# A change to a kernel

A Trainium2 kernel in raw Bass. Each change is traced through the code before it is run; then its result is given, and at the end why.

## The inputs

From the reference program:

~~~python
kernel_name = 'mk_perceiver_d2_seqx_r8_75a08e'
~~~

The reference program's inputs, by name, type and shape:

~~~text
x: float32 [8, 32, 256]
ctx_2048: float32 [8, 512, 256]
mask_BxS2_bk0: bool [8, 512]
L0_xattn_ln_w: float32 [256]
L0_xattn_ln_b: float32 [256]
L0_xattn_wq: float32 [2048, 256]
L0_xattn_wq_scale: float32 []
L0_xattn_q_in_scale: float32 [256]
L0_xattn_wqx: float32 [2048, 256]
L0_xattn_wqx_scale: float32 []
L0_xattn_qx_in_scale: float32 [256]
L0_xattn_wk: float32 [1024, 256]
L0_xattn_wk_scale: float32 []
L0_xattn_k_in_scale: float32 [256]
L0_xattn_wv: float32 [1024, 256]
L0_xattn_wv_scale: float32 []
L0_xattn_v_in_scale: float32 [256]
L0_xattn_w_kv_x: float32 [2048, 256]
L0_xattn_qln_w: float32 [128]
L0_xattn_qln_b: float32 [128]
L0_xattn_kln_w: float32 [128]
L0_xattn_kln_b: float32 [128]
L0_xattn_qxln_w: float32 [128]
L0_xattn_qxln_b: float32 [128]
L0_xattn_kxln_w: float32 [128]
L0_xattn_kxln_b: float32 [128]
L0_xattn_wproj: float32 [256, 4096]
L0_xattn_proj_w_scale: float32 []
L0_xattn_proj_in_scale: float32 []
L0_xattn_proj_smooth: float32 [4096]
L0_attn_Wxproj: float32 [129, 256]
L0_attn_Winproj: float32 [64, 256]
L0_attn_Woutproj: float32 [256, 64]
L0_attn_conv_w: float32 [256, 1, 4]
L0_attn_conv_b: float32 [256]
L0_attn_A_log: float32 [64]
L0_attn_D: float32 [256]
L0_ffn_Wr: float32 [256, 8]
L0_ffn_Wg: float32 [8, 256, 256]
L0_ffn_Wu: float32 [8, 256, 256]
L0_ffn_Wd: float32 [8, 256, 256]
L1_attn_Wq: float32 [256, 256]
L1_attn_Wk: float32 [256, 64]
L1_attn_Wv: float32 [256, 64]
L1_attn_Wo: float32 [256, 256]
L1_ffn_lut: float32 [16]
L1_ffn_gate_idx: int32 [688, 256]
L1_ffn_up_idx: int32 [688, 256]
L1_ffn_down_idx: int32 [256, 688]
~~~

## The kernel

This version passes the check below. Parts that the changes do not touch are left out, as marked.

~~~python
from contextlib import ExitStack
import concourse.bass as bass
from concourse import mybir
fp32 = mybir.dt.float32
fp32r = mybir.dt.float32r
bf16 = mybir.dt.bfloat16
u16 = mybir.dt.uint16
u8 = mybir.dt.uint8
i32 = mybir.dt.int32
ALU = mybir.AluOpType
ACT = mybir.ActivationFunctionType
AX = mybir.AxisListType.X
DS = bass.DynSlice
B, S, C, NK = 8, 32, 256, 512
T = B * S
TT, CT, KT = T // 128, C // 128, NK // 128
G, HPG, D = 8, 2, 128
NH = G * HPG
NCH = 6
VARIANT = [0, 0, 1, 3, 3, 2]
SCALED = [0, 1, 3, 2]
EPS = 1e-5
# ... lines 23 to 26 left out
LUTN = 16
NLUT = 3 * CT * IPAD
FP8_MAX = 448.0
ROUND = 1.5 * 2.0 ** 20
FP8_MIN_NORMAL = 2.0 ** -6
COL, _n = {}, 0
# ... lines 33 to 36 left out
    COL[_name] = slice(_n, _n + _w)
    _n += _w
NVEC = _n
CONST, _n = {}, 0
for _name, _w in [("ident", 128), ("ones", 128), ("center", 128), ("mixed", S), ("cos", S), ("sin", S), ("iota", LUTN)]:
    CONST[_name] = slice(_n, _n + _w)
    _n += _w
# ... lines 44 to 50 stand in the diff
    ("ctx_hi0", CT * NK, FRONT, LOOP), ("beta", NH * T, FRONT, LAST), ("A_hi", CT * NK, FRONT, LAST),
    ("sq", 512, FRONT, LAST), ("qfront", 1024, FRONT, LAST),
    ("gu_a", 2 * 2 * CT * C, LAST, TAIL, "wkT"), ("gu_b", 2 * 2 * CT * C, LAST, TAIL, "wkc"),
# ... lines 54 to 71 left out
def place():
    at, done = {}, []
    for name, words, first, last, *over in WORDS:
# ... lines 75 to 79 left out
                break
            spot = max(spot, q)
# ... lines 82 to 88 stand in the diff
         ("mix4", 4, "act")]
RING_AT, RING_OWNER = {}, []
for _name, _w, _who in RING:
    RING_AT[_name] = len(RING_OWNER)
    RING_OWNER += [_who] * _w
def reads(who, upto):
    return RING_OWNER[:upto].count(who)
ZORDER = [0, 1, 2, 3, 4]
def build(nc, io, out):
    ctx = ExitStack()
    with ctx:
# ... lines 100 to 111 left out
        PS = ctx.enter_context(nc.psum_tensor("PS", [128, 4096], fp32))
        def sem(name):
            return ctx.enter_context(nc.semaphore(name))
        def buf(name, *dims, skip=0, dtype=fp32):
            n = 1
            for d in dims:
                n *= d
            wide = {fp32: 1, fp32r: 1, i32: 1, bf16: 2, u8: 4}[dtype]
            v = tensors[name, dtype if dtype == fp32r else fp32][:, skip:skip + -(-n // wide)]
            if dtype not in (fp32, fp32r):
                v = v.bitcast(dtype)
            if len(dims) == 2:
                return v.rearrange("p (a b) -> p a b", a=dims[0])
            if len(dims) == 3:
                return v.rearrange("p (a b c) -> p a b c", a=dims[0], b=dims[1])
            return v
        def bank(n, *dims):
            v = PS[:, n * 512:(n + 1) * 512]
            if len(dims) == 2:
                return v[:, 0:dims[0] * dims[1]].rearrange("p (a b) -> p a b", a=dims[0])
            if len(dims) == 3:
                return v[:, 0:dims[0] * dims[1] * dims[2]].rearrange("p (a b c) -> p a b c", a=dims[0], b=dims[1])
            return v
        consts, vec = buf("consts", NCONST), buf("vec", NVEC)
        def const(name):
            return consts[:, CONST[name]]
        def col(name, i=0):
            return vec[:, COL[name].start + i:COL[name].start + i + 1]
        ident, ones = const("ident"), const("ones")
        _at = [0]
        def small(*dims):
            n = 1
            for d in dims:
                n *= d
            v = buf("small", *dims, skip=_at[0])
            _at[0] += n
            return v
# ... lines 149 to 154 stand in the diff
        mcol, mbeta, mshift, offset = small(4), small(4), small(4), small(B, 4)
        lut_gap = small(LUTN // 2)
        pscale = small(1)
        negA = small(1)
        nbias = small(NH)
        logit, eq, cand = small(TT, NE), small(TT, NE), small(TT, NE)
        oh = [small(TT, NE), small(TT, NE)]
        top, best, gate2, prob = small(2, TT), small(2, TT), small(2, TT), small(2, TT)
# ... lines 163 to 169 stand in the diff
        ld_chunk = [sem("ld_chunk0"), sem("ld_chunk1")]
        ld_wpc, ld_wpx = sem("ld_wpc"), sem("ld_wpx")
        ld_idx = [sem("ld_idx0"), sem("ld_idx1"), sem("ld_idx2")]
# ... lines 173 to 179 stand in the diff
        ctx_hi_ready, ctx_split, A_hi_ready, A_split = (sem(n) for n in ("ctx_hi_ready", "ctx_split", "A_hi_ready",
                                                                         "A_split"))
        z_act, deviations, y_core = (sem(n) for n in ("z_act", "deviations", "y_core"))
        xs_ready, wk_centered, bk_ready = sem("xs_ready"), sem("wk_centered"), sem("bk_ready")
        proj_full, proj_read = sem("proj_full"), sem("proj_read")
        z_ready = sem("z_ready")
        ring_full = sem("ring_full")
        ring_read = {"act": sem("ring_read_act"), "dve": sem("ring_read_dve")}
        shifted_core, exp_core, weights_core = (sem(n) for n in ("shifted_core", "exp_core", "weights_core"))
        core_full, core_added = sem("core_full"), sem("core_added")
        eps_ready, loop_over = sem("eps_ready"), sem("loop_over")
        ld_ctxT, ld_ctx = [sem("ld_ctxT0"), sem("ld_ctxT1")], [sem("ld_ctx0"), sem("ld_ctx1")]
        kx_full, sq_ready, krstd_ready, krs_ready, beta_turned = (sem(n) for n in ("kx_full", "sq_ready", "krstd_ready",
                                                                                   "krs_ready", "beta_turned"))
        st_full, scaled, sum_read, mxf_ready, tr_full, m_ready, mb_full = (sem(n) for n in (
            "st_full", "scaled", "sum_read", "mxf_ready", "tr_full", "m_ready", "mb_full"))
        shifted, p_ready, psum_ready, sum_full, r_ready, pctx, px_ready = (sem(n) for n in (
            "shifted", "p_ready", "psum_ready", "sum_full", "r_ready", "pctx", "px_ready"))
# ... lines 198 to 203 stand in the diff
            def __call__(self, ins):
                ins.then_inc(self.s, 1)
# ... lines 206 to 213 left out
        def newton(dve, step, r, r0, v, t):
            step(nc.vector.tensor_tensor(t, r0, r0, ALU.mult))
            step(nc.vector.scalar_tensor_tensor(t, t, -0.5, v, ALU.mult, ALU.mult))
            step(nc.vector.scalar_tensor_tensor(r, t, 1.5, r0, ALU.add, ALU.mult))
        def stats(dve, step, n, srcs, k):
            for i, src in enumerate(srcs):
                last = nc.vector.bn_stats(st[:, i, :], src)
            step(last)
            for i in range(n):
                last = nc.vector.bn_aggr(mv[:, i, :], st[:, i, :])
            last.then_inc(ln_var, 1)
            dve.wait_ge(ln_var, k + 1)
            step(nc.vector.tensor_scalar(var[:, 0:n], mv[:, 0:n, 1], EPS, None, ALU.add))
            dve.wait_ge(ln_rstd, k + 1)
            newton(dve, step, rs[:, 0:n], rs0[:, 0:n], var[:, 0:n], nt[:, 0:n])
        def act_rstd(act, step, n, k, src=None, scale=1.0):
# ... lines 230 to 241 stand in the diff
        y_q, e_q, m_q = (buf("qtmp", 512, skip=256 * i, dtype=bf16) for i in range(3))
        t_q = buf("qtmp", 512, skip=768)
        def round_fp8(step, n, dst):
            step(nc.vector.tensor_scalar(m_bf[:, 0:n].bitcast(u16), y_bf[:, 0:n].bitcast(u16), 0x7F80, None,
                                         ALU.bitwise_and))
            step(nc.vector.tensor_scalar(m_bf[:, 0:n], m_bf[:, 0:n], FP8_MIN_NORMAL, ROUND, ALU.max, ALU.mult))
# ... lines 248 to 261 stand in the diff
        y_all = [buf("wch", 8, T, skip=2048 + 1024 * n, dtype=bf16) for n in range(2)]
        bk = wide[:, 0:32]
        catc = buf("catc", NH, T)
        assert at["A_last"] == at["A_first"] + NH * C
        A = buf("A", B, CT, NH * S)
        beta = buf("beta", 4, T)
        ctxT = [buf("ctxT_ring", CT, NK), buf("ctxT_ring", CT, NK, skip=CT * NK)]
# ... lines 269 to 284 left out
        ctx_hi = [buf("ctx_hi0", CT, NK, dtype=fp32r), buf("ctx_hi1", CT, NK, dtype=fp32r)]
# ... lines 286 to 292 left out
        def keep_clock(n, nb):
            for _ in range(n):
                nc.tensor.matmul(bank(nb), busy[:, 0:128], busy, start=True, stop=True)
        def loop_pe(pe, turn, mix_core, scores_core):
            def step(b, k, pair=None, prev=True, more=True, late_pair=None):
                scores(b, k)
                if prev:
                    mix(b - 1, 1 - k, 0)
                maxima(b)
                if prev:
                    mix(b - 1, 1 - k, 1)
                    total(b - 1)
                spread(b)
                if pair is not None:
                    values(pair, 0)
                    values(pair, 1)
                if late_pair is not None:
                    keys(b + 1, 1 - k, range(2))
                    values(late_pair, 0)
                    values(late_pair, 1)
                    keys(b + 1, 1 - k, range(2, KT))
                elif more:
                    keys(b + 1, 1 - k)
# ... lines 316 to 402 left out
            def values(p, hf):
# ... lines 404 to 408 left out
                for g in range(4 * hf, 4 * hf + 4):
                    for c in range(CT):
                        last = nc.tensor.matmul(bank(3 if hf else 7)[:, (g % 4) * 128:(g % 4 + 1) * 128],
                                                wvT[:, c, g * D:(g + 1) * D], px[:, c, 2 * g:2 * g + 2, :],
# ... lines 413 to 419 stand in the diff
            mix_core(3)
# ... lines 421 to 485 left out
            def step(b, k, prev=True, more=True, next_context=True):
                if more:
                    split_A(act, b + 1)
                if b:
                    for m in range(3):
                        leaf(act, b - 1, m)
                if prev:
                    inverse(b - 1)
                if next_context:
                    split_context(b + 2, k)
                if more:
                    for t in range(KT):
                        squares(b + 1, 1 - k, t)
                    key_rstd(b + 1, 1 - k)
                exponentials(b, k)
# ... lines 501 to 534 left out
        def leaf(act, k, m):
# ... lines 536 to 541 left out
            nc.scalar.activation(lutt[:, m, :], low_bit[:, m, :], ACT.Identity, scale=lut_gap[:, k:k + 1],
                                 bias=col("lut", 2 * k)).then_inc(lut_leaf, 1)
# ... lines 544 to 566 left out
        def loop_dve(dve, self_step, quantize_core):
# ... lines 568 to 588 left out
            def step(b, k, pair=None, next_context=True, late_pair=None):
                score_tiles(b, k)
                lo_of_A(dve, b + 1)
                sums(b - 1, 1 - k)
                maxima(b)
                term(dve, b - 1, 0)
                shift(b, k)
                normalise(b - 1, 1 - k)
                if pair is not None:
                    read_values(pair, 0)
                    quantize_values(pair, 0)
                if next_context:
                    lo_of_context(dve, b + 2, k)
                if b == 4:
                    split_weights()
                term(dve, b - 1, 1)
                if pair is not None:
                    read_values(pair, 1)
                    quantize_values(pair, 1)
                term(dve, b - 1, 2)
                if late_pair is not None:
                    for hf in range(2):
                        read_values(late_pair, hf)
                        quantize_values(late_pair, hf)
                key_scale(b + 1, 1 - k)
# ... lines 614 to 665 left out
            def normalise(b, k):
                dve.wait_ge(r_ready, b + 1)
                nc.vector.scalar_tensor_tensor(nm, bank(2), -1.0, R, ALU.mult, ALU.mult).then_inc(sum_read, 1)
                dve.wait_ge(sum_read, b + 1)
                self_step(nc.vector.scalar_tensor_tensor(R, nm, 2.0, R, ALU.add, ALU.mult))
                dve.wait_ge(pctx, 2 * b + 2)
                if k == 0 and not (isinstance(b, int) and b == 0):
                    dve.wait_ge(v_full, b)
                for c in range(CT):
                    nc.vector.tensor_tensor(px[:, c, :, k * S:(k + 1) * S], bank(5 + c, NH, S),
                                            R.rearrange("p (a q) -> p a q", a=NH), ALU.mult).then_inc(px_ready, 1)
            def read_values(p, hf):
                dve.wait_ge(v_full, 2 * p + hf + 1)
                src = bank(3 if hf else 7, 8, 64)
# ... lines 680 to 682 left out
            def quantize_values(p, hf):
                heads = slice(8 * hf, 8 * hf + 8)
                dve.wait_ge(v_read, 2 * p + hf + 2)
                self_step(nc.vector.tensor_scalar(y_q, y_q, FP8_MAX, -FP8_MAX, ALU.min, ALU.max))
                dst = catx[:, heads, DS(2 * S * p, 2 * S)]
# ... lines 688 to 734 left out
            for hf in range(2):
                heads = slice(8 * hf, 8 * hf + 8)
# ... lines 737 to 795 left out
        first_ready, x_ready, turned, hT_ready, diag_d, hpad_zero = (sem(n) for n in (
# ... lines 797 to 810 left out
        ITEMS = [(e, (0, 1)) for e in range(NE - 2)] + [(e, (j,)) for j in range(TT) for e in (NE - 2, NE - 1)]
# ... lines 812 to 818 left out
        SCORED, PROBED, READ, KEYED, ASKED, VALUED = (6, 7), (0, 1), (2, 3), (6, 1), (7, 2), (0, 3)
# ... lines 820 to 855 left out
        def tail_pe(pe):
# ... lines 857 to 899 left out
            def gate_up(n):
                e, halves = ITEMS[n]
# ... lines 902 to 923 left out
            def down(n):
                e, halves = ITEMS[n]
# ... lines 926 to 1077 left out
            ffn_in(1, 1, 1)
            ffn_down(1, 0)
# ... lines 1080 to 1086 stand in the diff
            act.wait_ge(loop_over, 3)
            for c in range(CT):
                last = nc.scalar.activation(diagD[:, c, :], ident, ACT.Copy, scale=col("ssm_d", c))
# ... lines 1090 to 1096 left out
            nc.scalar.activation(sy, sy, ACT.Ln, bias=ones[0:SSM, 0:1]).then_inc(soft_out, 1)
            act.wait_ge(soft_in, 1)
            nc.scalar.activation(sa, sx, ACT.Exp, scale=negA[0:SSM, :]).then_inc(decay, 1)
            def hi_of_experts(e):
                act.wait_ge(ld_e[e % 4], 16 * (e // 4 + 1))
                if e > 1:
                    act.wait_ge(gu_full, 2 * e - 2)
# ... lines 1104 to 1110 stand in the diff
                nc.scalar.activation(hT_hi[:, :, t], hT[:, :, t], ACT.Copy).then_inc(hT_hi_ready, 1)
            act.wait_ge(gap_ready, 1)
            nc.scalar.activation(gate2[:, 0, :], gate2[:, 1, :], ACT.Exp).then_inc(gap_exp, 1)
# ... lines 1114 to 1120 left out
            for n in range(len(ITEMS)):
                silu(n)
                if n + 2 < NE - 2:
                    hi_of_experts(n + 2)
                if 1 <= n <= 3:
# ... lines 1126 to 1132 stand in the diff
                act.wait_ge(sc_shift, j + 1)
                nc.scalar.activation(pr[:, j, :], pr[:, j, :], ACT.Exp, bias=amax[:, j:j + 1],
                                     accum_out=asum[:, j:j + 1]).then_inc(sc_exp, 1)
            def copy_probs(j):
                act.wait_ge(pt_full, j + 1)
                nc.scalar.activation(pT[:, j, :], bank(PROBED[j]), ACT.Copy).then_inc(pt_ready_act, 1)
            def copy_values(j):
                act.wait_ge(qkv_full, 3 * j + 3)
                nc.scalar.activation(vr[:, j, :], bank(VALUED[j])[:, 0:256], ACT.Copy).then_inc(v_ready, 1)
# ... lines 1142 to 1186 left out
            add_terms(pool, LUT_STEPS + 1)
# ... lines 1188 to 1204 stand in the diff
            def pad_half(j):
                dve.wait_ge(turned, j + 1)
# ... lines 1207 to 1211 left out
            def read_turned(j):
                dve.wait_ge(turned, 3 + j)
# ... lines 1214 to 1298 left out
            def add_expert(n):
                e, halves = ITEMS[n]
# ... lines 1301 to 1307 left out
                last.then_inc(moe_added, 1)
            def half_stats(k, j):
# ... lines 1310 to 1319 stand in the diff
            def read_half(k, j):
                dve.wait_ge(turned, 2 * k - 1 + j)
# ... lines 1322 to 1397 left out
            def rotary_shift(j):
                m = slice(16 * j, 16 * j + 16)
                dve.wait_ge(rsc_full, j + 1)
                src = PS[:, 2048:4096].rearrange("p (g q) -> p g q", g=4)[:, :, 0:128]
# ... lines 1402 to 1452 left out
        block = ctx.enter_context(nc.Block())
# ... lines 1454 to 1465 stand in the diff
                if n == 3:
                    for b in range(2):
                        sp.dma_start(ctxT[b], io["ctxT"][b]).then_inc(ld_ctxT[b], 16)
                        sp.dma_start(keysr[b], io["ctx"][b]).then_inc(ld_ctx[b], 16)
                    sp.dma_start(wvT, io["wvT"]).then_inc(ld_wvT, 16)
            sp.wait_ge(ring_full, RING_AT["scores3"] + 1)
            sp.dma_start(wpc, io["wproj"][:, 0:NH, :]).then_inc(ld_wpc, 16)
            sp.wait_ge(ring_full, RING_AT["mix4"] + 4)
# ... lines 1474 to 1483 left out
            for i in range(1, 3):
# ... lines 1485 to 1488 left out
                if i == 1:
                    sp.dma_start(wpx, io["wproj"][:, NH:2 * NH, :]).then_inc(ld_wpx, 16)
# ... lines 1491 to 1494 left out
        def _(pe):
            def ring(name, i=0):
                u = RING_AT[name] + i
                if u >= 4:
# ... lines 1499 to 1520 stand in the diff
                                                start=c == 0, stop=c == CT - 1)
                    last.then_inc(proj_full, 1)
            def turn(n):
                pe.wait_ge(z_ready, ZORDER.index(n) + 1)
                pe.wait_ge(z_act, ZORDER.index(n) + 1)
                for i in range(4):
# ... lines 1527 to 1532 left out
                    last.then_inc(ring_full, 1)
            def cross_queries(n):
                pe.wait_ge(ring_read["act"], reads("act", RING_AT[f"turn{n}"] + 4))
                pe.wait_ge(bk_ready, 1)
                o, by_quadrant = bank(ring(f"beta{n}")), zlnT.rearrange("p (j q) t -> p q j t", q=4)
# ... lines 1538 to 1552 stand in the diff
                    pe.wait_ge(ring_read["act"], reads("act", RING_AT["turn3"] + 4))
                    o = bank(ring("scores3"))
                for g in range(4):
                    for j in range(TT):
                        for b4 in range(4):
                            q0, t0, c0 = 32 * b4, 128 * j + 32 * b4, (2 * g + j) * 64
                            last = nc.tensor.matmul(o[q0:q0 + 32, c0:c0 + 64], kT[:, 4 * low + g, t0:t0 + 32],
                                                    zq[low][:, 2 * g:2 * g + 2, t0:t0 + 32], start=True, stop=True)
                last.then_inc(low_full if low else ring_full, 1)
# ... lines 1562 to 1568 stand in the diff
                for g in range(4):
# ... lines 1570 to 1575 left out
                last.then_inc(ring_full, 4)
            pe.wait_ge(ld_wkn, 16)
            for i in range(4):
                nc.tensor.matmul(bank(ring("center", i)), const("center"), wkn[:, i * 512:(i + 1) * 512],
# ... lines 1580 to 1587 stand in the diff
            cross_queries(1)
            turn(2)
# ... lines 1590 to 1596 left out
        def _(act):
            step = Steps(act, act_step)
            nc.scalar.preload_act_table_set("natural_log_exp_and_others")
            act.wait_ge(eps_ready, 1)
            def read_ring(name, i, dst, **kw):
                u = RING_AT[name] + i
                act.wait_ge(ring_full, u + 1)
                nc.scalar.activation(dst, bank(4 + u % 4, *dst.shape[1:]) if len(dst.shape) > 2 else bank(4 + u % 4),
                                     ACT.Copy, **kw).then_inc(ring_read["act"], 1)
            def read_chunk(n, quarters=range(4)):
# ... lines 1607 to 1614 stand in the diff
                        act.wait_ge(ring_full, RING_AT["turn2"] + 4)
# ... lines 1616 to 1633 stand in the diff
                    last = nc.scalar.activation(hd, hd, ACT.Identity, scale=rs[:, 8 + i:9 + i], bias=nbias[:, 8 + i:9 + i])
                last.then_inc(z_act, 1)
            def read_turn(n, dst, w, b):
                for i in range(4):
                    act.wait_ge(ring_full, RING_AT[f"turn{n}"] + i + 1)
# ... lines 1639 to 1670 stand in the diff
                read_turn(4, zq[1], "qln_w", "qln_b")
            def core_exponentials(n):
                act.wait_ge(shifted_core, n + 1)
                nc.scalar.activation(at_p[n], at_s[n], ACT.Exp, scale=SCALE).then_inc(exp_core, 1)
            def smooth(n):
                act.wait_ge(ring_full, RING_AT[f"mix{n + 3}"] + 4)
                for i in range(8):
                    src = PS[:, 2048:4096].rearrange("p (b g j h q) -> p g h b j q", b=4, g=4, j=TT, h=HPG)[:, i // 2, i % 2]
# ... lines 1679 to 1684 left out
                nc.scalar.activation(nt[:, 31:32], nt[:, 0:1], ACT.Copy).then_inc(ring_read["act"], 4)
            loop_act(act, step, read_queries, core_exponentials, smooth)
            tail_act(act, step)
# ... lines 1688 to 1694 stand in the diff
        def _(dve):
# ... lines 1696 to 1753 stand in the diff
                nc.vector.scalar_tensor_tensor(nbias, mv[:, :, 0], -0.5, rs[:, 0:NH], ALU.mult, ALU.mult)\
                    .then_inc(deviations, 1)
                dve.wait_ge(deviations, k + 1)
                for i in range(8):
                    hd = r[:, 0, i * D:(i + 1) * D]
# ... lines 1759 to 1786 stand in the diff
                    nc.vector.transpose(at_s[low].rearrange("p a q -> p (a q)"), bank(3)).then_inc(low_read, 1)
                    dve.wait_ge(low_read, 1)
                else:
                    dve.wait_ge(ring_full, RING_AT["scores3"] + 1)
                    nc.vector.transpose(at_s[low].rearrange("p a q -> p (a q)"), bank(4 + RING_AT["scores3"] % 4))\
                        .then_inc(ring_read["dve"], 1)
                    dve.wait_ge(ring_read["dve"], reads("dve", RING_AT["scores3"] + 1))
# ... lines 1794 to 1816 left out
def kernel(**inputs):
# ... lines 1818 to 1826 left out
    X, M = "L0_xattn_", "L0_attn_"
# ... lines 1828 to 1837 left out
    vectors = np.ascontiguousarray(np.concatenate(cols, 1))
# ... lines 1839 to 1845 left out
    consts = np.ascontiguousarray(np.concatenate([
        np.eye(128), np.ones((128, 128)), np.eye(128) - 1.0 / D, mixed, cos, sin,
        np.broadcast_to(np.arange(LUTN)[None, :], (128, LUTN))], 1).astype(f32))
    chunks = [a[X + "wqx"][:1024], a[X + "wqx"][1024:], a[X + "wk"], a[X + "wq"][:1024], a[X + "wq"][1024:], a[X + "wv"]]
# ... lines 1850 to 1852 left out
    def heads(w, n):
# ... lines 1854 to 1870 left out
        "consts": consts, "vectors": vectors, "x": tiles(a["x"].reshape(T, C)),
        "wk_nat": wkv[:1024].reshape(G, D, C).transpose(1, 0, 2).reshape(128, G * C),
        "chunks": np.stack([tiles(w.T) for w in chunks]),
        "wkT": tiles(wkv[:1024].T), "wvT": tiles(wkv[1024:].T), "wproj": tiles(a[X + "wproj"].T),
# ... lines 1875 to 1885 left out
    io, sent = {}, {}
    for name, v in arrays.items():
        v = np.ascontiguousarray(v)
        sent["in_" + name] = v
        io[name] = nc.dram_tensor("in_" + name, v.shape, mybir.dt.from_np(v.dtype), kind="ExternalInput").ap()
# ... lines 1891 to 1894 left out
~~~

## The check

Each version is built for the chip and then run in the instruction-level simulator with its race detector on. The run must end, and the outputs must be finite and agree with the reference within bounds. A version can fail by a data race, a semaphore race, a deadlock, NaN or inf, wrong values, a read of memory that it has not written, or a refusal by the build. The simulator fills memory that was never written with NaN and refuses most reads of bytes that still belong to an earlier tile.

## Change 1, to the kernel above

~~~diff
--- before.py
+++ after.py
@@ -44,7 +44,7 @@
 NCONST = _n
 FRONT, LOOP, LAST, TAIL, LATE = range(5)
 WORDS = [
-    ("consts", NCONST, FRONT, LATE), ("vec", NVEC, FRONT, LATE), ("small", 936, FRONT, LATE),
+    ("consts", NCONST, FRONT, LATE), ("vec", NVEC, FRONT, LATE), ("small", 960, FRONT, LATE),
     ("x", TT * C, FRONT, LATE), ("A_first", NH * C, FRONT, TAIL),
     ("A_last", NH * C, FRONT, LOOP), ("ctxT_ring", 2 * CT * NK, FRONT, LAST), ("ctx_ring", 2 * KT * C, FRONT, LAST),
     ("wkT", CT * G * D, FRONT, LOOP), ("wvT", CT * G * D, FRONT, LAST), ("wkc", G * C, FRONT, LOOP),
@@ -82,7 +82,7 @@
         at[name] = spot
         done.append((spot, words, first, last))
     return at, max(p + w for p, w, _, _ in done)
-RING = [("lnT", 4, "dve"), ("center", 4, "act")]
+RING = [("center", 4, "act")]
 for _n in (0, 1):
     RING += [(f"turn{_n}", 4, "act"), (f"beta{_n}", 1, "act"), (f"A{_n}", 8, "act")]
 RING += [("turn2", 4, "act"), ("turn3", 4, "act"), ("scores3", 1, "dve"), ("turn4", 4, "act"), ("mix3", 4, "act"),
@@ -149,6 +149,7 @@
         st, mv = small(NH, 6), small(NH, 2)
         var, rs0, rs, nt = small(32), small(32), small(32), small(32)
         inv_scale, inv_smooth = small(4 * CT), small(2 * NH)
+        in_gain, in_bias, eps_twice = small(4 * CT), small(4 * CT), small(1)
         amax, asum = small(32), small(32)
         ssq, krs0, krs = small(2, KT, G), small(KT, G), small(2, KT, G)
         kvar, knt, eps = small(KT, G), small(KT, G), small(1)
@@ -163,7 +164,7 @@
         mixw, mixt = small(TT, NE), small(TT, NE)
         iota8, wide = small(TT, NE), small(128)
         attends = small(TT)
-        assert _at[0] <= 936, _at
+        assert _at[0] <= 960, _at
         x = buf("x", TT, C)
         h, hT = buf("h", TT, C), buf("hT", CT, T)
         ld_const, ld_x, ld_wkn, ld_wkT, ld_wvT = (sem(n) for n in ("ld_const", "ld_x", "ld_wkn", "ld_wkT", "ld_wvT"))
@@ -173,7 +174,7 @@
         dve_step, act_step, pool_step = sem("dve_step"), sem("act_step"), sem("pool_step")
         ln_var, ln_rstd, ln_done = sem("ln_var"), sem("ln_rstd"), sem("ln_done")
         low_full, low_read = sem("low_full"), sem("low_read")
-        u_ready = sem("u_ready")
+        ld_vec, x_turned, lnT_kept, key_read = (sem(n) for n in ("ld_vec", "x_turned", "lnT_kept", "key_read"))
         catc_ready = sem("catc_ready")
         wpx_hi_ready, wpx_split = sem("wpx_hi_ready"), sem("wpx_split")
         wk_hi_ready, wk_split = sem("wk_hi_ready"), sem("wk_split")
@@ -198,6 +199,8 @@
         v_full, v_read, catx_ready, proj_out = (sem(n) for n in ("v_full", "v_read", "catx_ready", "proj_out"))
         idx_ready, bits_ready, lut_leaf, lut_term = (sem(n) for n in ("idx_ready", "bits_ready", "lut_leaf", "lut_term"))
         lut_added = [sem("lut_added0"), sem("lut_added1"), sem("lut_added2")]
+        def chunk_reads(n, q):
+            return 4 * (n - (n > 2)) + q + 1
         class Steps:
             def __init__(self, eng, s):
                 self.eng, self.s, self.base, self.k = eng, s, 0, 0
@@ -230,12 +233,6 @@
             act.wait_ge(ln_var, k + 1)
             step(nc.scalar.activation(rs0[:, 0:n], mv[:, 0:n, 1] if src is None else src, ACT.Ln, scale=scale, bias=eps))
             nc.scalar.activation(rs0[:, 0:n], rs0[:, 0:n], ACT.Exp, scale=-0.5).then_inc(ln_rstd, 1)
-        def token_norm(dve, step, src, dst, k):
-            stats(dve, step, TT, [src[:, j, :] for j in range(TT)], k)
-            for j in range(TT):
-                last = nc.vector.tensor_scalar(dst[:, j, :], src[:, j, :], mv[:, j, 0:1], rs[:, j:j + 1],
-                                               ALU.subtract, ALU.mult)
-            return last
         y_bf = buf("qfront", 1024, dtype=bf16)
         m_bf = buf("qfront", 1024, skip=512, dtype=bf16)
         catc_flat = [buf("catc", 4 * T, skip=4 * T * n) for n in range(4)]
@@ -248,14 +245,14 @@
             step(nc.vector.tensor_tensor(dst, y_bf[:, 0:n], m_bf[:, 0:n], ALU.add))
             return nc.vector.tensor_tensor(dst, dst, m_bf[:, 0:n], ALU.subtract)
         wkn = buf("raw", G * C, skip=2048)
-        wkc = buf("wkc", G, C)
+        wkc = buf("zu", G, C, skip=8 * T)
         wkT, wvT = buf("wkT", CT, G * D), buf("wvT", CT, G * D)
         wch = [buf("wch", CT, 1024), buf("wch", CT, 1024, skip=2048)]
         wpc = buf("zu", NH, C)
         raw = [buf("raw", TT, 1024), buf("raw", TT, 1024, skip=2048)]
         RAW_SLOT = {0: 0, 1: 1, 2: 0, 3: 1, 4: 0}
         lnT, xs = buf("lnT", CT, T), buf("xs", 4, CT, T)
-        zlnT, uT, kT, v = buf("zu", 8, T), buf("zu", 8, T, skip=8 * T), buf("kT", G, T), buf("v", TT, 1024)
+        zlnT, kT, v = buf("zu", 8, T), buf("kT", G, T), buf("v", TT, 1024)
         zq = [zlnT, buf("xs", 8, T)]
         at_s = [buf("attn", 16, 32, skip=1024 * n) for n in range(2)]
         at_p = [buf("attn", 16, 32, skip=1024 * n + 512) for n in range(2)]
@@ -413,7 +410,7 @@
                                                 start=c == 0, stop=c == CT - 1)
                 last.then_inc(v_full, 1)
             pe.wait_ge(wk_split, 1)
-            pe.wait_ge(proj_read, 22)
+            pe.wait_ge(proj_read, chunk_reads(5, 1))
             keys(0, 0, range(1))
             turn(4)
             keys(0, 0, range(1, 2))
@@ -1080,7 +1077,7 @@
             ffn_down(1, 1)
         def tail_act(act, step):
             def first_rstd(j):
-                act.wait_ge(ln_var, 8 + j)
+                act.wait_ge(ln_var, 7 + j)
                 step(nc.scalar.activation(rs0[:, j:j + 1], mv[:, j, 1:2], ACT.Ln, bias=eps))
                 nc.scalar.activation(rs0[:, j:j + 1], rs0[:, j:j + 1], ACT.Exp, scale=-0.5).then_inc(ln_rstd, 1)
             first_rstd(0)
@@ -1104,7 +1101,7 @@
                 nc.scalar.activation(wgu_hi[e % 2], wgu[e % 4], ACT.Copy).then_inc(gu_hi_ready, 1)
             hi_of_experts(0)
             hi_of_experts(1)
-            act_rstd(act, step, TT, 9)
+            act_rstd(act, step, TT, 8)
             for j in range(TT):
                 t = slice(128 * j, 128 * j + 128)
                 act.wait_ge(hT_ready, 2 + j)
@@ -1126,7 +1123,7 @@
                     leaf(act, LUTN // 2 - 1, n - 1)
             nc.scalar.preload_act_table_set("natural_log_exp_and_others")
             def half_rstd(k, j):
-                act.wait_ge(ln_var, 2 * k + 5 + j)
+                act.wait_ge(ln_var, 2 * k + 4 + j)
                 step(nc.scalar.activation(rs0[:, j:j + 1], mv[:, j, 1:2], ACT.Ln, bias=eps))
                 nc.scalar.activation(rs0[:, j:j + 1], rs0[:, j:j + 1], ACT.Exp, scale=-0.5).then_inc(ln_rstd, 1)
             def read_exponentials(j):
@@ -1188,17 +1185,17 @@
         def tail_dve(dve, step):
             def norm():
                 dve.wait_ge(x_ready, XC["ssm"])
-                stats(dve, step, TT, [x[:, j, :] for j in range(TT)], 9)
+                stats(dve, step, TT, [x[:, j, :] for j in range(TT)], 8)
                 for j in range(TT):
                     nc.vector.tensor_scalar(h[:, j, :], x[:, j, :], mv[:, j, 0:1], rs[:, j:j + 1],
                                             ALU.subtract, ALU.mult).then_inc(ln_done, 1)
             def first_stats(j):
                 step(nc.vector.bn_stats(st[:, j, :], x[:, j, :]))
                 nc.vector.bn_aggr(mv[:, j, :], st[:, j, :]).then_inc(ln_var, 1)
-                dve.wait_ge(ln_var, 8 + j)
+                dve.wait_ge(ln_var, 7 + j)
                 step(nc.vector.tensor_scalar(var[:, j:j + 1], mv[:, j, 1:2], EPS, None, ALU.add))
             def first_normal(j):
-                dve.wait_ge(ln_rstd, 8 + j)
+                dve.wait_ge(ln_rstd, 7 + j)
                 newton(dve, step, rs[:, j:j + 1], rs0[:, j:j + 1], var[:, j:j + 1], nt[:, j:j + 1])
                 nc.vector.tensor_scalar(h[:, j, :], x[:, j, :], mv[:, j, 0:1], rs[:, j:j + 1], ALU.subtract, ALU.mult)\
                     .then_inc(ln_done, 1)
@@ -1310,10 +1307,10 @@
                 dve.wait_ge(x_ready, 2 * k - 3 + j)
                 step(nc.vector.bn_stats(st[:, j, :], x[:, j, :]))
                 nc.vector.bn_aggr(mv[:, j, :], st[:, j, :]).then_inc(ln_var, 1)
-                dve.wait_ge(ln_var, 2 * k + 5 + j)
+                dve.wait_ge(ln_var, 2 * k + 4 + j)
                 step(nc.vector.tensor_scalar(var[:, j:j + 1], mv[:, j, 1:2], EPS, None, ALU.add))
             def half_normal(k, j):
-                dve.wait_ge(ln_rstd, 2 * k + 5 + j)
+                dve.wait_ge(ln_rstd, 2 * k + 4 + j)
                 newton(dve, step, rs[:, j:j + 1], rs0[:, j:j + 1], var[:, j:j + 1], nt[:, j:j + 1])
                 nc.vector.tensor_scalar(h[:, j, :], x[:, j, :], mv[:, j, 0:1], rs[:, j:j + 1], ALU.subtract, ALU.mult)\
                     .then_inc(ln_done, 1)
@@ -1454,12 +1451,12 @@
         @block.sync
         def _(sp):
             sp.dma_start(x, io["x"]).then_inc(ld_x, 16)
-            sp.dma_start(vec, io["vectors"]).then_inc(ld_const, 16)
+            sp.dma_start(vec, io["vectors"]).then_inc(ld_vec, 16)
             sp.dma_start(consts, io["consts"]).then_inc(ld_const, 16)
+            sp.dma_start(wkn, io["wk_nat"]).then_inc(ld_wkn, 16)
             sp.dma_start(wch[0], io["chunks"][0]).then_inc(ld_chunk[0], 16)
-            sp.dma_start(wkn, io["wk_nat"]).then_inc(ld_wkn, 16)
+            sp.dma_start(wch[1], io["chunks"][1]).then_inc(ld_chunk[1], 16)
             sp.dma_start(wkT, io["wkT"]).then_inc(ld_wkT, 16)
-            sp.dma_start(wch[1], io["chunks"][1]).then_inc(ld_chunk[1], 16)
             for n in range(2, NCH):
                 sp.wait_ge(proj_full, 4 * (n - 1))
                 sp.dma_start(wch[n % 2], io["chunks"][n]).then_inc(ld_chunk[n % 2], 16)
@@ -1499,22 +1496,25 @@
                     who = RING_OWNER[u - 4]
                     pe.wait_ge(ring_read[who], reads(who, u - 3))
                 return 4 + u % 4
-            pe.wait_ge(ld_const, 32)
-            keep_clock(14, 0)
+            pe.wait_ge(ld_const, 16)
+            keep_clock(8, 0)
             pe.wait_ge(ln_done, 1)
-            o = bank(ring("lnT"), CT, T)
+            o = bank(3, CT, T)
             for i in range(4):
                 j, c = i // CT, i % CT
                 last = nc.tensor.transpose(o[:, c, j * 128:j * 128 + 128], raw[0][:, j, c * 128:c * 128 + 128], ident)
-            last.then_inc(ring_full, 4)
-            keep_clock(5, 0)
-            def project(n):
+            last.then_inc(x_turned, 1)
+            def project(n, quarters=range(4)):
                 pe.wait_ge(xs_ready, SCALED.index(VARIANT[n]) + 1)
                 pe.wait_ge(ld_chunk[n % 2], 16 * (n // 2 + 1))
-                for q in range(4):
+                for q in quarters:
                     j, hf = q // 2, q % 2
-                    if n:
-                        pe.wait_ge(proj_read, 4 * n - 3 + q)
+                    if n == 0 and q == 3:
+                        pe.wait_ge(lnT_kept, 1)
+                    if n == 3:
+                        pe.wait_ge(key_read, q + 1)
+                    elif n:
+                        pe.wait_ge(proj_read, chunk_reads(n - 1, q))
                     for c in range(CT):
                         last = nc.tensor.matmul(bank(q), xs[:, VARIANT[n], c, j * 128:j * 128 + 128],
                                                 wch[n % 2][:, c, hf * 512:hf * 512 + 512],
@@ -1538,15 +1538,14 @@
                 for q in range(4):
                     last = nc.tensor.matmul(o[32 * q:32 * q + 32, :], bk, by_quadrant[:, q], start=True, stop=True)
                 last.then_inc(ring_full, 1)
-                pe.wait_ge(u_ready, n + 1)
                 for i in range(8):
                     g, c = i // CT, i % CT
                     nc.tensor.matmul(bank(ring(f"A{n}", i)), wkc[:, 4 * n + g, c * 128:c * 128 + 128],
-                                     uT[:, 2 * g:2 * g + 2, :], start=True, stop=True).then_inc(ring_full, 1)
+                                     zlnT[:, 2 * g:2 * g + 2, :], start=True, stop=True).then_inc(ring_full, 1)
             def scores_core(n):
                 low = n == 4
                 if low:
-                    pe.wait_ge(proj_read, 24)
+                    pe.wait_ge(proj_read, chunk_reads(5, 3))
                     pe.wait_ge(ring_read["act"], reads("act", RING_AT["turn4"] + 4))
                     o = bank(3)
                 else:
@@ -1562,7 +1561,7 @@
             def mix_core(n):
                 low = n == 4
                 pe.wait_ge(weights_core, n - 2)
-                pe.wait_ge(proj_read, 24)
+                pe.wait_ge(proj_read, chunk_reads(5, 3))
                 for i in range(4):
                     ring(f"mix{n}", i)
                 p = at_s[low].rearrange("p (g m) q -> p g (m q)", g=8)
@@ -1580,8 +1579,9 @@
                                  start=True, stop=True).then_inc(ring_full, 1)
             project(0)
             project(1)
+            project(2, range(2))
             turn(0)
-            project(2)
+            project(2, range(2, 4))
             cross_queries(0)
             turn(1)
             project(3)
@@ -1607,8 +1607,6 @@
                 for q in quarters:
                     j, hf = q // 2, q % 2
                     act.wait_ge(proj_full, 4 * n + q + 1)
-                    if n == 2 and q == 0:
-                        act.wait_ge(ring_full, RING_AT["turn0"] + 4)
                     if n == 3 and q == 0:
                         act.wait_ge(ring_full, RING_AT["turn1"] + 4)
                     if n == 4 and q == 0:
@@ -1616,18 +1614,20 @@
                     dst = v if n == 5 else raw[RAW_SLOT[n]]
                     nc.scalar.activation(dst[:, j, hf * 512:hf * 512 + 512], bank(q), ACT.Copy,
                                          scale=col("w_scale", VARIANT[n])).then_inc(proj_read, 1)
-            def cross_queries(n):
+            def read_beta(n):
                 read_ring(f"beta{n}", 0, beta[:, 2 * n:2 * n + 2, :])
-                for i in range(8):
+            def read_products(n, items):
+                for i in items:
                     g, c = i // CT, i % CT
                     u, h0 = RING_AT[f"A{n}"] + i, 8 * n + 2 * g
                     act.wait_ge(ring_full, u + 1)
                     nc.scalar.activation(A[:, :, c, h0 * S:(h0 + 2) * S].rearrange("p b (h s) -> p b h s", h=2),
                                          bank(4 + u % 4, 2, B, S).rearrange("p h b s -> p b h s"), ACT.Copy)\
                         .then_inc(ring_read["act"], 1)
-            def normalise(n):
+            def head_rstd(n):
+                act_rstd(act, step, NH, ZORDER.index(n) + 1, src=nt[:, 0:NH], scale=1.0 / D)
+            def scale_heads(n):
                 k = ZORDER.index(n)
-                act_rstd(act, step, NH, k + 2, src=nt[:, 0:NH], scale=1.0 / D)
                 act.wait_ge(deviations, k + 1)
                 for i in range(8):
                     hd = raw[RAW_SLOT[n]][:, 1, i * D:(i + 1) * D]
@@ -1639,32 +1639,47 @@
                     src = bank(4 + (RING_AT[f"turn{n}"] + i) % 4, 2, T)
                     nc.scalar.activation(dst[:, 2 * i:2 * i + 2, :], src, ACT.Identity, scale=col(w), bias=col(b))\
                         .then_inc(ring_read["act"], 1)
-            act_rstd(act, step, TT, 0)
-            act_rstd(act, step, TT, 1)
+            act.wait_ge(ln_var, 1)
+            step(nc.scalar.activation(rs0[:, 0:TT], mv[:, 0:TT, 1], ACT.Ln, scale=1.0 + EPS, bias=eps_twice))
+            nc.scalar.activation(rs0[:, 0:TT], rs0[:, 0:TT], ACT.Exp, scale=-0.5).then_inc(ln_rstd, 1)
+            act.wait_ge(x_turned, 1)
+            nc.scalar.activation(lnT, bank(3, CT, T), ACT.Copy).then_inc(lnT_kept, 1)
+            act.wait_ge(ld_vec, 16)
             for i in range(4):
-                read_ring("center", i, wkc[:, 2 * i:2 * i + 2, :])
+                read_ring("center", i, wkc[:, 2 * i:2 * i + 2, :], scale=col("kxln_w"))
             read_chunk(0)
-            normalise(0)
-            read_chunk(1)
+            read_chunk(1, range(1))
+            head_rstd(0)
+            read_chunk(1, range(1, 2))
+            scale_heads(0)
+            read_chunk(1, range(2, 4))
             read_turn(0, zlnT, "qxln_w", "qxln_b")
-            normalise(1)
-            read_chunk(2)
-            cross_queries(0)
+            head_rstd(1)
+            scale_heads(1)
+            read_beta(0)
+            read_products(0, range(8))
             read_turn(1, zlnT, "qxln_w", "qxln_b")
-            normalise(2)
-            read_chunk(3)
-            cross_queries(1)
-            act.wait_ge(ring_full, RING_AT["A1"] + 8)
+            read_chunk(3, range(1))
+            head_rstd(2)
+            read_chunk(3, range(1, 2))
+            scale_heads(2)
+            read_chunk(3, range(2, 4))
+            act.wait_ge(ld_ctxT[0], 16)
+            nc.scalar.activation(ctx_hi[0], ctxT[0], ACT.Copy).then_inc(ctx_hi_ready, 1)
+            read_beta(1)
+            read_products(1, range(6))
+            head_rstd(3)
+            read_products(1, range(6, 8))
+            scale_heads(3)
+            read_turn(2, kT, "kln_w", "kln_b")
+            read_chunk(4)
             act.wait_ge(wk_centered, 1)
             nc.scalar.activation(wk_hi, wkT, ACT.Copy).then_inc(wk_hi_ready, 1)
-            read_turn(2, kT, "kln_w", "kln_b")
-            normalise(3)
-            act.wait_ge(ld_ctxT[0], 16)
-            nc.scalar.activation(ctx_hi[0], ctxT[0], ACT.Copy).then_inc(ctx_hi_ready, 1)
-            read_chunk(4)
             read_turn(3, zlnT, "qln_w", "qln_b")
-            read_chunk(5, range(2))
-            normalise(4)
+            read_chunk(5, range(1))
+            head_rstd(4)
+            read_chunk(5, range(1, 2))
+            scale_heads(4)
             read_chunk(5, range(2, 4))
             split_A(act, 0)
             def read_queries():
@@ -1688,7 +1703,8 @@
         @block.gpsimd
         def _(pool):
             step = Steps(pool, pool_step)
-            nc.gpsimd.memset(eps, EPS).then_inc(eps_ready, 1)
+            step(nc.gpsimd.memset(eps, EPS))
+            nc.gpsimd.memset(eps_twice, EPS * EPS).then_inc(eps_ready, 1)
             loop_pool(pool, step)
             tail_pool(pool, step)
         @block.vector
@@ -1696,58 +1712,80 @@
             step = Steps(dve, dve_step)
             dve.wait_ge(ld_x, 16)
             h0 = raw[0][:, :, 0:C]
-            step(token_norm(dve, step, x, h0, 0))
-            token_norm(dve, step, h0, h0, 1).then_inc(ln_done, 1)
-            dve.wait_ge(ld_const, 32)
+            for j in range(TT):
+                last = nc.vector.bn_stats(st[:, j, :], x[:, j, :])
+            step(last)
+            for j in range(TT):
+                last = nc.vector.bn_aggr(mv[:, j, :], st[:, j, :])
+            last.then_inc(ln_var, 1)
+            dve.wait_ge(ln_var, 1)
+            step(nc.vector.tensor_scalar(var[:, 0:TT], mv[:, 0:TT, 1], 1.0 + EPS, EPS * EPS, ALU.mult, ALU.add))
+            dve.wait_ge(ln_rstd, 1)
+            newton(dve, step, rs[:, 0:TT], rs0[:, 0:TT], var[:, 0:TT], nt[:, 0:TT])
+            for j in range(TT):
+                last = nc.vector.tensor_scalar(h0[:, j, :], x[:, j, :], mv[:, j, 0:1], rs[:, j:j + 1],
+                                               ALU.subtract, ALU.mult)
+            last.then_inc(ln_done, 1)
+            dve.wait_ge(ld_vec, 16)
             step(nc.vector.reciprocal(inv_scale, vec[:, COL["in_scale"]]))
-            step(nc.vector.reciprocal(inv_smooth, vec[:, COL["smooth"]]))
-            table = vec[:, COL["lut"]].rearrange("p (k two) -> p k two", two=2)
-            step(nc.vector.tensor_tensor(lut_gap, table[:, :, 1], table[:, :, 0], ALU.subtract))
-            step(nc.vector.tensor_tensor(pscale, col("proj_w_scale"), col("proj_in_scale"), ALU.mult))
-            nc.vector.tensor_copy(bk, col("kxln_b").broadcast_to([128, 32])).then_inc(bk_ready, 1)
-            dve.wait_ge(ring_full, RING_AT["lnT"] + 4)
-            o = bank(4 + RING_AT["lnT"] % 4, CT, T)
-            for c in range(CT):
-                last = nc.vector.tensor_scalar(lnT[:, c, :], o[:, c, :], col("ln_w", c), col("ln_b", c),
-                                               ALU.mult, ALU.add)
-            last.then_inc(ring_read["dve"], 4)
-            dve.wait_ge(ring_read["dve"], 4)
-            def scaled_input(n):
+            by_variant = inv_scale.rearrange("p (n c) -> p n c", n=4)
+            for name, folded in (("ln_w", in_gain), ("ln_b", in_bias)):
+                last = nc.vector.tensor_tensor(folded.rearrange("p (n c) -> p n c", n=4), by_variant,
+                                               vec[:, COL[name]].unsqueeze(1).broadcast_to([128, 4, CT]), ALU.mult)
+            step(last)
+            def scaled_input(n, turned):
                 yv = y_bf[:, 0:CT * T].rearrange("p (c t) -> p c t", c=CT)
                 for c in range(CT):
-                    last = nc.vector.tensor_scalar(yv[:, c, :], lnT[:, c, :], inv_scale[:, n * CT + c:n * CT + c + 1],
-                                                   FP8_MAX, ALU.mult, ALU.min)
+                    i = n * CT + c
+                    last = nc.vector.tensor_scalar(yv[:, c, :], turned[:, c, :], in_gain[:, i:i + 1],
+                                                   in_bias[:, i:i + 1], ALU.mult, ALU.add)
                 step(last)
-                step(nc.vector.tensor_scalar(y_bf[:, 0:CT * T], y_bf[:, 0:CT * T], -FP8_MAX, None, ALU.max))
+                step(nc.vector.tensor_scalar(y_bf[:, 0:CT * T], y_bf[:, 0:CT * T], FP8_MAX, -FP8_MAX, ALU.min, ALU.max))
                 step(round_fp8(step, CT * T, xs[:, n].rearrange("p c t -> p (c t)")))
                 for c in range(CT):
                     last = nc.vector.tensor_scalar(xs[:, n, c, :], xs[:, n, c, :], col("in_scale", n * CT + c), None,
                                                    ALU.mult)
                 last.then_inc(xs_ready, 1)
                 dve.wait_ge(xs_ready, SCALED.index(n) + 1)
-            scaled_input(0)
-            dve.wait_ge(ld_wkT, 16)
-            heads = wkT.rearrange("p c (g d) -> p (c g) d", g=G)
-            step(nc.vector.tensor_reduce(nt[:, 0:CT * G], heads, AX, ALU.add))
-            step(nc.vector.tensor_scalar(nt[:, 0:CT * G], nt[:, 0:CT * G], 1.0 / D, None, ALU.mult))
-            nc.vector.tensor_tensor(heads, heads, nt[:, 0:CT * G].unsqueeze(2).broadcast_to([128, CT * G, D]),
-                                    ALU.subtract).then_inc(wk_centered, 1)
-            def norm_heads(n):
-                k = ZORDER.index(n)
+            key_heads = wkT.rearrange("p c (g d) -> p (c g) d", g=G)
+            key_means = amax[:, 0:CT * G]
+            def key_weight_means():
+                dve.wait_ge(ld_wkT, 16)
+                step(nc.vector.tensor_reduce(key_means, key_heads, AX, ALU.add))
+                step(nc.vector.tensor_scalar(key_means, key_means, 1.0 / D, None, ALU.mult))
+            def center_key_weights():
+                nc.vector.tensor_tensor(key_heads, key_heads, key_means.unsqueeze(2).broadcast_to([128, CT * G, D]),
+                                        ALU.subtract).then_inc(wk_centered, 1)
+            def read_keys(quarters):
+                dve.wait_ge(ring_full, RING_AT["turn0"] + 4)
+                for q in quarters:
+                    j, hf = q // 2, q % 2
+                    dve.wait_ge(proj_full, 4 * 2 + q + 1)
+                    nc.vector.tensor_scalar(raw[RAW_SLOT[2]][:, j, hf * 512:hf * 512 + 512], bank(q),
+                                            col("w_scale", VARIANT[2]), None, ALU.mult).then_inc(key_read, 1)
+            def head_stats(n, halves=range(TT)):
                 r = raw[RAW_SLOT[n]]
-                for j in range(TT):
-                    dve.wait_ge(proj_read, 4 * n + 2 * j + 2)
+                for j in halves:
+                    if n == 2:
+                        dve.wait_ge(key_read, 2 * j + 2)
+                    else:
+                        dve.wait_ge(proj_read, chunk_reads(n, 2 * j + 1))
                     for i in range(8):
                         last = nc.vector.bn_stats(st[:, 8 * j + i, :], r[:, j, i * D:(i + 1) * D])
                 step(last)
+            def head_variances(n):
+                k = ZORDER.index(n)
                 step(nc.vector.tensor_tensor(mv[:, :, 0], st[:, :, 1], st[:, :, 4], ALU.add))
                 step(nc.vector.tensor_tensor(mv[:, :, 1], st[:, :, 1], st[:, :, 4], ALU.subtract))
                 step(nc.vector.tensor_tensor(nt[:, 0:NH], st[:, :, 2], st[:, :, 5], ALU.add))
                 step(nc.vector.scalar_tensor_tensor(mv[:, :, 1], mv[:, :, 1], D / 4.0, mv[:, :, 1], ALU.mult, ALU.mult))
                 nc.vector.tensor_tensor(nt[:, 0:NH], nt[:, 0:NH], mv[:, :, 1], ALU.add).then_inc(ln_var, 1)
-                dve.wait_ge(ln_var, k + 3)
+                dve.wait_ge(ln_var, k + 2)
                 step(nc.vector.tensor_scalar(var[:, 0:NH], nt[:, 0:NH], 1.0 / D, EPS, ALU.mult, ALU.add))
-                dve.wait_ge(ln_rstd, k + 3)
+            def scale_heads(n):
+                k = ZORDER.index(n)
+                r = raw[RAW_SLOT[n]]
+                dve.wait_ge(ln_rstd, k + 2)
                 if k:
                     dve.wait_ge(z_act, k)
                 newton(dve, step, rs[:, 0:NH], rs0[:, 0:NH], var[:, 0:NH], nt[:, 0:NH])
@@ -1759,28 +1797,40 @@
                     last = nc.vector.tensor_scalar(hd, hd, rs[:, i:i + 1], nbias[:, i:i + 1], ALU.mult, ALU.add)
                 last.then_inc(z_ready, 1)
                 dve.wait_ge(z_ready, k + 1)
-            def read_turn_cross(n):
-                u0 = RING_AT[f"turn{n}"]
-                if n:
-                    dve.wait_ge(ring_full, RING_AT[f"A{n - 1}"] + 8)
-                for i in range(4):
-                    dve.wait_ge(ring_read["act"], reads("act", u0 + i + 1))
-                    last = nc.vector.tensor_scalar(uT[:, 2 * i:2 * i + 2, :], zlnT[:, 2 * i:2 * i + 2, :],
-                                                   col("kxln_w"), None, ALU.mult)
-                last.then_inc(u_ready, 1)
-            norm_heads(0)
-            scaled_input(1)
-            read_turn_cross(0)
-            norm_heads(1)
-            scaled_input(3)
-            norm_heads(2)
-            read_turn_cross(1)
-            scaled_input(2)
-            norm_heads(3)
+            dve.wait_ge(x_turned, 1)
+            scaled_input(0, bank(3, CT, T))
+            step(nc.vector.reciprocal(inv_smooth, vec[:, COL["smooth"]]))
+            table = vec[:, COL["lut"]].rearrange("p (k two) -> p k two", two=2)
+            step(nc.vector.tensor_tensor(lut_gap, table[:, :, 1], table[:, :, 0], ALU.subtract))
+            step(nc.vector.tensor_tensor(pscale, col("proj_w_scale"), col("proj_in_scale"), ALU.mult))
+            nc.vector.tensor_copy(bk, col("kxln_b").broadcast_to([128, 32])).then_inc(bk_ready, 1)
+            dve.wait_ge(lnT_kept, 1)
+            scaled_input(1, lnT)
+            head_stats(0, range(1))
+            key_weight_means()
+            head_stats(0, range(1, 2))
+            head_variances(0)
+            scale_heads(0)
+            head_stats(1)
+            head_variances(1)
+            read_keys(range(2))
+            scale_heads(1)
+            read_keys(range(2, 4))
+            scaled_input(3, lnT)
+            center_key_weights()
+            head_stats(2)
+            head_variances(2)
+            scale_heads(2)
+            scaled_input(2, lnT)
+            head_stats(3)
+            head_variances(3)
+            scale_heads(3)
             dve.wait_ge(wk_hi_ready, 1)
             nc.vector.tensor_tensor(wk_lo, wkT, wk_hi, ALU.subtract).then_inc(wk_split, 1)
             lo_of_context(dve, 0, 0)
-            norm_heads(4)
+            head_stats(4)
+            head_variances(4)
+            scale_heads(4)
             def core_scores(low):
                 if low:
                     dve.wait_ge(low_full, 1)
~~~

### Trace

**Step 1. Hunks in order.**
- `small` grows from 936 to 960, with the assert. `in_gain`, `in_bias` and `eps_twice` are added (8+8+1 = 17 words).
- RING loses `lnT`, so every unit moves down by 4.
- `u_ready` is replaced by `ld_vec`, `x_turned`, `lnT_kept`, `key_read`. `chunk_reads` is new and `token_norm` goes.
- `wkc` moves to the second half of `zu`; `uT` goes.
- `proj_read`, `ln_var` and `ln_rstd` constants change.
- SP reorders loads and splits `ld_const`.
- PE: `lnT` transposes go to bank 3, `project` takes quarters, and A products read `zlnT`.
- ACT: new front order, with `wkc` scaled by `kxln_w`.
- Pool: a second memset.
- DVE: one combined norm, folded gains, chunk 2 read by DVE, split head routines.

**Step 2. Space and ring.** 17 added words fit the 24 added. `wkc` takes G*C = 2048 words at 8*T = 2048, inside the 4096 words that `wpc` already uses in `zu`. Ring starts are now center 0, turn0 4, beta0 8, A0 9, turn1 17, beta1 21, A1 22, turn2 30, turn3 34, scores3 38, turn4 39. A shift by 4 leaves every `4 + u % 4` unchanged. The only printed DVE unit left before mixing is scores3; `reads("dve", 39)` is 1 and its transpose adds 1. Consistent.

**Step 3. Is the merged norm the same mathematics?** The product of the two rstd factors is 1/sqrt(v+e) times 1/sqrt(v/(v+e)+e), which is 1/sqrt(v(1+e)+e²). ACT uses `scale=1.0 + EPS, bias=eps_twice` and DVE uses `1.0 + EPS, EPS * EPS`. They agree. Pool writes `eps`, steps, then writes `eps_twice` with `eps_ready`, for which ACT waits first.

**Step 4. Counts.** `ln_var` is now 1 for the norm and 2..6 for the five heads. `head_rstd` passes index+1, so `act_rstd` waits index+2, as DVE does. The tail's first halves are 7 and 8; `stats(..., 8)` waits 9; `half_*` drop by one. `ln_rstd` moves alike. `proj_read` skips chunk 2: chunk 0 gives 1-4, chunk 1 5-8, chunk 3 9-12, chunk 4 13-16, chunk 5 17-20. `chunk_reads(3,0)` = 9 and `chunk_reads(5,3)` = 20. The old 22 becomes 18. All match.

**Step 5. Loads.** `ld_const` is now only `consts`, 16, and PE waits 16. DVE and ACT wait `ld_vec` 16 before `vec`. Any wait on `ld_const` in left-out lines cannot be judged. `wkn` lies in `raw[1]`; ACT reads all four center units, whose matmuls have then ended, before `read_chunk(1)` writes `raw[1]`.

**Step 6. Folded gains.** `in_gain` is inv_scale*ln_w and `in_bias` inv_scale*ln_b, indexed n*CT+c. `turned*gain+bias` equals the old (z*w+b)*inv_scale apart from rounding, and the clamp follows in one instruction. For A, center leaves d' on the partition, and `scale=col("kxln_w")` multiplies that row; the old code scaled `zlnT` on the same partition. beta still reads unscaled `zlnT`. Equal products.

**Step 7. Can the new order lock?** PE runs project(0), project(1), project(2, 0-1). The last needs `proj_read` 5 and 6. ACT reaches 5, then `head_rstd(0)` waits `ln_var` 2, which DVE gives after `proj_read` 4 and `lnT_kept`. ACT then reads q1 for 6. `scale_heads(0)` gives z_act 1 and z_ready 1, so turn(0) goes. DVE `read_keys(range(2))` needs `ring_full` 8 and `proj_full` 10, both from PE work already free. project(2, 2-3) needs `proj_read` 7 and 8, which ACT gives before `read_turn(0)`. Middle trip: project(3) waits `key_read` q+1 and xs_ready 3; DVE gives both before `head_stats(2)`. A1's last unit, u = 29, waits 26 ACT reads; `read_products(1, range(6))` reaches 28 before `head_rstd(3)`. Last: `head_stats(4)` waits 14 and 16, which `read_chunk(4)` gives. No cycle appears in printed lines.

**Step 8. Overwrites.** `read_turn(1)` rewrites `zlnT` after ACT has waited for all eight A0 products. `read_keys` writes `raw[0]` after `ring_full` 8, so turn(0) has read it. `wk_hi` loses its explicit A1 wait, but `read_products(1, range(6, 8))` on the same engine waits `ring_full` 30 earlier. `rs` and `nbias` are guarded by `z_act, k`. `key_means` in `amax` has no printed competing use between its write and `center_key_weights`. `wpc` enters `zu` only after scores3, when A1 has ended.

**Step 9. Who touches bank 3 at the start?** PE writes `o = bank(3, CT, T)` and ends with `then_inc(x_turned, 1)`. ACT does `act.wait_ge(x_turned, 1)` and reads the whole bank into `lnT`. DVE does `dve.wait_ge(x_turned, 1)` and calls `scaled_input(0, bank(3, CT, T))`, whose two `tensor_scalar` instructions read the same bank on all 128 partitions. PE's rewrite at project(0) q = 3 waits `lnT_kept` and xs_ready 1, so write-after-read is closed.

Are the two readers ordered against each other? DVE's `wait_ge(lnT_kept, 1)` stands after `scaled_input(0, ...)`, only before `scaled_input(1, lnT)`. ACT waits for nothing that DVE signals after that read. Both become free on one increment: ACT has finished its rstd, and DVE needs only `vec` and the gains. With `vec` early both start together.

The Trainium skill's PSUM page counts a ScalarE read against a VectorE read of one bank × quadrant as a collision, reads against reads included, with wrong data. The old ring had one owner per unit, and the removed lines had DVE alone reading `lnT`'s bank. This co-read is new.

**Step 10. Other bank pairs.** `read_keys` takes banks 0-3 alone, ordered by `proj_full` and `key_read`; ACT is then on banks 4-7 or on chunk 1 banks it has finished before `proj_read` lets PE rewrite them. No second pair is found.

**Step 11. Weighing.** Counts, algebra, lifetimes and waits close. What stays open is the unordered ACT and DVE access to bank 3 after `x_turned`, which the code puts on every run. Nothing is written in it, so a detector that compares only reads with writes would let it through; the values would then be right. The forecast is a PSUM bank conflict, held with moderate confidence.

Verdict before the run: it fails with a data race (chance of passing: 47 in 100).

### Result

The version failed with a data race.

~~~text
PsumBankConflict: PSUM bank conflict (core 0): Activation READ(PS) and the earlier DVE READ(PS) both use PSUM bank 3, partitions 0-31, and nothing orders them: the earlier instruction is DVE instruction #15 and engine Activation is only synchronized with DVE instructions through #10.
Prior Instruction I-3169 : DVE TensorScalarPtr out=[dt.bfloat16@qfront_dt.float32_set+256:[[2048, 128], [1, 256]]] in=[dt.float32@PS_set+1792:[[4096, 128], [1, 256]], dt.float32@small_dt.float32_set+297:[[960, 128], [1, 1]], dt.float32@small_dt.float32_set+305:[[960, 128], [1, 1]]] op0=AluOpType.mult reverse0=False op1=AluOpType.add reverse1=False apply_transpose=False is_tensor_scalar_addr=False is_scalar_tensor_tensor=False is_tensor_tensor_scan=False negate_second_output=False  update:S[dve_step]++1
Current Instruction I-2156 : ACT Activation wait:S[x_turned]>=1 out=[dt.float32@lnT_dt.float32_set:[[512, 128], [1, 512]]] in=[dt.float32@PS_set+1536:[[4096, 128], [1, 512]], 0, 1, 0] func=ActivationFunctionType.Copy  update:S[lnT_kept]++1
~~~

## Trying a fix

Step 9 found it: after `x_turned`, the ACT copy of bank 3 into `lnT` (I-2156) and the DVE read in `scaled_input(0, bank(3, CT, T))` (I-3169) are unordered. DVE must wait for `lnT_kept` first; making ACT wait for `xs_ready` would add the rounding chain.

~~~diff
--- before.py
+++ after.py
@@ -1799,4 +1799,5 @@
                 dve.wait_ge(z_ready, k + 1)
             dve.wait_ge(x_turned, 1)
+            dve.wait_ge(lnT_kept, 1)
             scaled_input(0, bank(3, CT, T))
             step(nc.vector.reciprocal(inv_smooth, vec[:, COL["smooth"]]))
~~~

`lnT_kept` rises when the ACT read completes, so DVE reads bank 3 only afterwards. The ACT copy needs only `x_turned`, so no cycle forms. PE rewrites the bank after `lnT_kept` and `xs_ready` 1, which follow both reads. No count or space changes, and the later `lnT_kept` wait becomes redundant. The remaining risk is a second fault in the reordered front or its left-out aliases, which the early stop may have hidden. Chance of passing: 80 in 100.

The patched version passed the check.

The run confirms that ordering DVE's bank 3 read after the ACT copy clears the conflict and that nothing else fails the check; the patched version was not run on a chip. The patch cures the fault and keeps the direct bank read. It gives up DVE's freedom to start at `x_turned`, a wait now implied by `lnT_kept`. Making ACT wait for `xs_ready` would be another place to mend.

## Why change 1 failed

The deciding rule is stated by the message and by the Trainium skill's PSUM page: two engines that access one bank × quadrant at the same time collide, reads against reads included, so something must order them.

A chip would be harmed if the reads overlap: the skill reports `PSUM_COLLISION`, status 1004, and mostly wrong data for colliding readers. Not run on a chip. The former kernel had DVE alone read the turned input in the lines shown.

The trace in hindsight. Step 9 decided it. Recounted and right: 17 added words in 24; ring starts 0, 4, 8, 9, 17, 21, 22, 30, 34, 38, 39; chunk 5 quarter 1 gives 18, quarter 3 gives 20; `ln_var` 2 to 6 for the heads.

Step 11's doubt, whether a detector compares reads with reads, is settled for two engines on one PSUM bank × quadrant: there this one does. Step 7's finding of no cycle, and the values in steps 3 and 6, agree with the pass of the patched version, which keeps those lines. Step 5 left `ld_const` waits in left-out lines open, and step 8's `amax` line rested on printed uses only; the patched version passed with both unchanged.

To carry over. When a change lets a second engine read a PSUM bank × quadrant that another engine also reads, look for an order, by one semaphore or a chain of them, from the last access of either reader to the start of the other; one producer increment that releases both orders neither.
